# Start-up rework of the q/k projections: split query-weight load, key-weight remainder moved to the Pool engine, and reordered passes for the second sequence pair

A Trainium2 kernel in raw Bass, reviewed for correctness before it was run.

## The reference

~~~python
import numpy as np
import jax
import jax.numpy as jnp
def _softmax(x, axis=-1):
    return jax.nn.softmax(x, axis=axis)
def _gelu(x):
    return jax.nn.gelu(x, approximate=True)
def _silu(x):
    return jax.nn.silu(x)
def _sigmoid(x):
    return jax.nn.sigmoid(x)
def _layernorm(x, axis=-1, eps=1e-05):
    m = jnp.mean(x, axis=axis, keepdims=True)
    v = jnp.var(x, axis=axis, keepdims=True)
    return (x - m) / jnp.sqrt(v + eps)
def _scatter_add(tgt, idx, src, axis=0):
    return tgt.at[idx].add(src)
def _segment_sum(src, seg, n):
    return jax.ops.segment_sum(src, seg, n)
kernel_name = 'mk_seq_postln_d1_jaxref_r8_bedf1a'
def setup_inputs(seed: int=0):
    np.random.seed(seed)
    _w = jnp.asarray
    def _L0_attn_setup():
        import jax, jax.numpy as jnp
        import numpy as np
        HIDDEN = 256
        HEADS = 8
        HEAD_DIM = HIDDEN // HEADS
        EPS = 1e-05
        def _position_thetas(head_dim, scale=10000.0):
            x = jnp.linspace(0.0, 1.0, head_dim // 2)
            thetas = 1.0 / scale ** x
            return jnp.repeat(thetas, 2)
        def _decay_gammas(num_heads):
            x = jnp.linspace(np.log(1 / 32), np.log(1 / 64), num_heads)
            return 1.0 - jnp.exp(x)
        def _decay_mask(n, s, gammas):
            qpos = jnp.arange(n, dtype=jnp.float32)[:, None]
            kpos = jnp.arange(s, dtype=jnp.float32)[None, :]
            dist = qpos - kpos
            dist = jnp.where(dist < 0, jnp.inf, dist)
            return gammas[:, None, None] ** dist[None]
        def _multiply_by_i(x):
            xe = x[..., ::2]
            xo = x[..., 1::2]
            return jnp.stack((-xo, xe), axis=-1).reshape(x.shape)
        def _theta_shift(x, sin, cos):
            return x * cos + _multiply_by_i(x) * sin
        key = jax.random.key(seed)
        ks = jax.random.split(key, 10)
        std = 0.02
        x = jax.random.normal(ks[0], (2, 512, HIDDEN), dtype=jnp.float32)
        def lin(k):
            return jax.random.normal(k, (HIDDEN, HIDDEN), dtype=jnp.float32) * std
        return {'x': x, 'w_q': lin(ks[1]), 'b_q': jnp.zeros((HIDDEN,), jnp.float32), 'w_k': lin(ks[2]), 'b_k': jnp.zeros((HIDDEN,), jnp.float32), 'w_v': lin(ks[3]), 'b_v': jnp.zeros((HIDDEN,), jnp.float32), 'w_g': lin(ks[4]), 'b_g': jnp.zeros((HIDDEN,), jnp.float32), 'w_o': lin(ks[5]), 'b_o': jnp.zeros((HIDDEN,), jnp.float32), 'gn_weight': jnp.ones((HIDDEN,), jnp.float32), 'gn_bias': jnp.zeros((HIDDEN,), jnp.float32)}
    _L0_attn_in = _L0_attn_setup()
    def _L0_ffn_setup():
        import jax, jax.numpy as jnp
        import numpy as np
        E, H, I = (8, 256, 512)
        TOP_K = 1
        B, S = (1, 256)
        key = jax.random.key(seed)
        ks = jax.random.split(key, 7)
        std = 0.02
        return {'hidden_states': jax.random.normal(ks[0], (B, S, H), dtype=jnp.float32), 'router_w': jax.random.normal(ks[1], (E, H), dtype=jnp.float32) * std, 'gate_up_proj': jax.random.normal(ks[2], (E, H, 2 * I), dtype=jnp.float32) * std, 'down_proj': jax.random.normal(ks[3], (E, I, H), dtype=jnp.float32) * std, 'shared_gate_w': jax.random.normal(ks[4], (H, I), dtype=jnp.float32) * std, 'shared_up_w': jax.random.normal(ks[5], (H, I), dtype=jnp.float32) * std, 'shared_down_w': jax.random.normal(ks[6], (I, H), dtype=jnp.float32) * std}
    _L0_ffn_in = _L0_ffn_setup()
    _d = {'L0_attn_x': _L0_attn_in['x'], 'L0_attn_w_q': _L0_attn_in['w_q'], 'L0_attn_b_q': _L0_attn_in['b_q'], 'L0_attn_w_k': _L0_attn_in['w_k'], 'L0_attn_b_k': _L0_attn_in['b_k'], 'L0_attn_w_v': _L0_attn_in['w_v'], 'L0_attn_b_v': _L0_attn_in['b_v'], 'L0_attn_w_g': _L0_attn_in['w_g'], 'L0_attn_b_g': _L0_attn_in['b_g'], 'L0_attn_w_o': _L0_attn_in['w_o'], 'L0_attn_b_o': _L0_attn_in['b_o'], 'L0_attn_gn_weight': _L0_attn_in['gn_weight'], 'L0_attn_gn_bias': _L0_attn_in['gn_bias'], 'L0_ffn_router_w': _L0_ffn_in['router_w'], 'L0_ffn_gate_up_proj': _L0_ffn_in['gate_up_proj'], 'L0_ffn_down_proj': _L0_ffn_in['down_proj'], 'L0_ffn_shared_gate_w': _L0_ffn_in['shared_gate_w'], 'L0_ffn_shared_up_w': _L0_ffn_in['shared_up_w'], 'L0_ffn_shared_down_w': _L0_ffn_in['shared_down_w']}
    _x0 = _d['L0_attn_x']
    _d['L0_attn_x'] = jax.random.normal(jax.random.fold_in(jax.random.key(seed), 1), (16, 256, 256), dtype=_x0.dtype)
    del _x0
    return _d
def reference(L0_attn_x, L0_attn_w_q, L0_attn_b_q, L0_attn_w_k, L0_attn_b_k, L0_attn_w_v, L0_attn_b_v, L0_attn_w_g, L0_attn_b_g, L0_attn_w_o, L0_attn_b_o, L0_attn_gn_weight, L0_attn_gn_bias, L0_ffn_router_w, L0_ffn_gate_up_proj, L0_ffn_down_proj, L0_ffn_shared_gate_w, L0_ffn_shared_up_w, L0_ffn_shared_down_w):
    def _L0_attn_ref(x, w_q, b_q, w_k, b_k, w_v, b_v, w_g, b_g, w_o, b_o, gn_weight, gn_bias):
        import jax, jax.numpy as jnp
        import numpy as np
        HIDDEN = 256
        HEADS = 8
        HEAD_DIM = HIDDEN // HEADS
        EPS = 1e-05
        def _position_thetas(head_dim, scale=10000.0):
            x = jnp.linspace(0.0, 1.0, head_dim // 2)
            thetas = 1.0 / scale ** x
            return jnp.repeat(thetas, 2)
        def _decay_gammas(num_heads):
            x = jnp.linspace(np.log(1 / 32), np.log(1 / 64), num_heads)
            return 1.0 - jnp.exp(x)
        def _decay_mask(n, s, gammas):
            qpos = jnp.arange(n, dtype=jnp.float32)[:, None]
            kpos = jnp.arange(s, dtype=jnp.float32)[None, :]
            dist = qpos - kpos
            dist = jnp.where(dist < 0, jnp.inf, dist)
            return gammas[:, None, None] ** dist[None]
        def _multiply_by_i(x):
            xe = x[..., ::2]
            xo = x[..., 1::2]
            return jnp.stack((-xo, xe), axis=-1).reshape(x.shape)
        def _theta_shift(x, sin, cos):
            return x * cos + _multiply_by_i(x) * sin
        B, N, _ = x.shape
        q = x @ w_q + b_q
        k = x @ w_k + b_k
        v = x @ w_v + b_v
        g = x @ w_g + b_g
        def split(t):
            return t.reshape(B, N, HEADS, HEAD_DIM).transpose(0, 2, 1, 3)
        q, k, v = (split(q), split(k), split(v))
        thetas = _position_thetas(HEAD_DIM)
        pos = jnp.arange(N, dtype=jnp.float32)[:, None] * thetas[None, :]
        sin = jnp.sin(pos)[None, None]
        cos = jnp.cos(pos)[None, None]
        q = _theta_shift(q, sin, cos)
        k = _theta_shift(k, sin, cos)
        gammas = _decay_gammas(HEADS)
        mask = _decay_mask(N, N, gammas)
        scale = HEAD_DIM ** 0.5
        sim = jnp.einsum('bhnd,bhsd->bhns', q, k / scale) * mask[None]
        ret = jnp.einsum('bhns,bhsd->bhnd', sim, v)
        ret = ret.transpose(0, 2, 1, 3).reshape(B, N, HIDDEN)
        r = ret.reshape(B, N, HEADS, HEAD_DIM)
        mean = r.mean(axis=-1, keepdims=True)
        var = r.var(axis=-1, keepdims=True)
        r = (r - mean) / jnp.sqrt(var + EPS)
        ret = r.reshape(B, N, HIDDEN) * gn_weight + gn_bias
        gate = jax.nn.silu(g) * ret
        return gate @ w_o + b_o
    def _L0_ffn_ref(hidden_states, router_w, gate_up_proj, down_proj, shared_gate_w, shared_up_w, shared_down_w):
        import jax, jax.numpy as jnp
        import numpy as np
        E, H, I = (8, 256, 512)
        TOP_K = 1
        B, S = (1, 256)
        orig_shape = hidden_states.shape
        x = hidden_states.reshape(-1, H)
        T = x.shape[0]
        logits = x @ router_w.T
        top_vals, top_idx = jax.lax.top_k(logits, TOP_K)
        scores = jnp.full_like(logits, -jnp.inf)
        scores = scores.at[jnp.arange(T)[:, None], top_idx].set(top_vals)
        scores = jax.nn.sigmoid(scores.astype(jnp.float32)).astype(logits.dtype)
        xr = x[None, :, :] * scores.T[:, :, None]
        gate_up = jnp.einsum('eth,ehf->etf', xr, gate_up_proj)
        gate, up = jnp.split(gate_up, 2, axis=-1)
        routed = jnp.einsum('etf,efh->eth', up * jax.nn.silu(gate), down_proj)
        routed_sum = routed.sum(axis=0)
        shared = jax.nn.silu(x @ shared_gate_w) * (x @ shared_up_w) @ shared_down_w
        return (shared + routed_sum).reshape(orig_shape)
    x = L0_attn_x
    x = _layernorm(x + _L0_attn_ref(x, L0_attn_w_q, L0_attn_b_q, L0_attn_w_k, L0_attn_b_k, L0_attn_w_v, L0_attn_b_v, L0_attn_w_g, L0_attn_b_g, L0_attn_w_o, L0_attn_b_o, L0_attn_gn_weight, L0_attn_gn_bias), axis=-1)
    x = _layernorm(x + _L0_ffn_ref(x, L0_ffn_router_w, L0_ffn_gate_up_proj, L0_ffn_down_proj, L0_ffn_shared_gate_w, L0_ffn_shared_up_w, L0_ffn_shared_down_w), axis=-1)
    return x
_drawn_inputs = setup_inputs
def setup_inputs(seed=0):
    import zlib
    import numpy as np
    out = dict(_drawn_inputs(seed))
    spreads = {'L0_attn_b_q': (0.0, 0.409),
     'L0_attn_b_k': (0.0, 0.1),
     'L0_attn_b_v': (0.0, 0.1),
     'L0_attn_b_g': (0.0, 0.441),
     'L0_attn_b_o': (0.0, 0.1),
     'L0_attn_gn_weight': (1.0, 0.6),
     'L0_attn_gn_bias': (0.0, 0.8)}
    factors = {'L0_ffn_router_w': 6.642,
     'L0_ffn_gate_up_proj': 6.261,
     'L0_ffn_down_proj': 6.254,
     'L0_ffn_shared_gate_w': 8.0,
     'L0_ffn_shared_up_w': 8.0,
     'L0_ffn_shared_down_w': 8.0}
    for name, (base, spread) in spreads.items():
        noise = np.random.default_rng([zlib.crc32(name.encode()), seed]).standard_normal(out[name].shape)
        drawn = base * np.exp(spread * noise) if base else spread * noise
        out[name] = jnp.asarray(drawn.astype(out[name].dtype))
    for name, factor in factors.items():
        out[name] = (out[name] * factor).astype(out[name].dtype)
    return out
~~~

## The kernel before

This version passed the check below.

Parts that the change does not touch are left out, as marked.

~~~python
from contextlib import ExitStack
import numpy as np
import concourse.bass as bass
from concourse import mybir
F32 = mybir.dt.float32
F32R = mybir.dt.float32r
I32 = mybir.dt.int32
ALU = mybir.AluOpType
ACT = mybir.ActivationFunctionType
X = mybir.AxisListType.X
P = 128
SEQS, SEQ, D = 16, 256, 256
HEADS = 8
HD = D // HEADS
HALF = HD // 2
PAIRS = SEQS // 2
TOK = 2 * SEQ
TILES = TOK // P
NTILE = SEQS * SEQ // P
KT = D // P
EXPERTS, FF = 8, 512
FT = FF // P
SLOTS = NTILE + EXPERTS - 1
TOKENS = SEQS * SEQ
EARLY = NTILE - TILES - (EXPERTS - 1)
ROWS = 5
BLANKS = 5
OUTS = 4
TURNS = 8
RESTS = 3
LAST = SLOTS - 1
HALF_FF = FF // 2
PARTED = {3: (0, 1), 4: (2, 3), 5: (4, 5), 6: (6, 7)}
SEATS = (EXPERTS - 1) * TOKENS + SLOTS * P
SEAT = 3
EPS = 1e-5
N_IN = 8
ROUTE = 13
PASSES = ((0, 0), (0, 1), (1, 0))
def build(nc, x, w_q, b_q, w_k, b_k, w_v, b_v, w_g, b_g, w_o, b_o, gn_w, gn_b, router_w,
          gate_up, down, sh_gate, sh_up, sh_down, x_t, rotation, squares, token_seats, free_seats, out):
    ctx = ExitStack()
    with ctx:
        def scratch(name, shape, dt=F32):
            return nc.dram_tensor(name, shape, dt, kind="Internal").ap()
        def f32(ap):
            return ap.bitcast(F32)
        def tensors(stack):
            return lambda name, shape, dt=F32: stack.enter_context(nc.sbuf_tensor(name, shape, dt))
# ... lines 50 to 189 left out
        duo = [ctx.enter_context(nc.psum_tensor(f"duo{i}", [P, 2, 512], F32)) for i in range(4)]
        def sim_duo(a, j):
            return (duo[0], duo[1], duo[3])[j % 3] if a == PAIRS - 1 else duo[j % 2]
        def sim_ring(a):
            return 3 if a == PAIRS - 1 else 2
        def q_k_bank(t, s):
            if t == 0:
                return duo[3 - s // 2][:, s % 2, :]
# ... lines 198 to 206 left out
        def x1T_duo(f):
            return duo[0] if f == PAIRS - 2 else x1_duo(f)
        def xT_of(t):
            return x1T if t == 1 else xT
        def new(name):
            return ctx.enter_context(nc.semaphore(name))
        class sig:
            ident_in = new("ident_in")
            first_in = new("first_in")
            bias_in = new("bias_in")
            bias_g_in = new("bias_g_in")
            c_in = new("c_in")
            r_in = new("r_in")
            wq_in = new("wq_in")
            wk_in = new("wk_in")
            wv_in = new("wv_in")
            wg_in = new("wg_in")
            warm_ok = new("warm_ok")
            raw_in = new("raw_in")
            w_hi = new("w_hi")
            w_lo = new("w_lo")
            center = new("center")
            blank_ok = new("blank_ok")
            rot_in = [new(f"rot_in{i}") for i in range(4)]
            xin = new("xin")
            xres_in = new("xres_in")
            xT_hi = new("xT_hi")
            xT_lo = new("xT_lo")
            qk_ps = new("qk_ps")
            prod_ok = new("prod_ok")
            turned_ok = new("turned_ok")
            swap_ok = new("swap_ok")
            v_ps = new("v_ps")
            v_ok = new("v_ok")
# ... lines 241 to 370 left out
        def _(sp):
# ... lines 372 to 383 left out
            sp.dma_start(bias_g[:, :], b_g.rearrange("(p k) -> p k", k=KT)).then_inc(sig.bias_g_in, 16)
            sp.wait_ge(sig.xT_lo, KT)
            sp.wait_ge(sig.qk_ps, 1)
            sp.dma_start(x_in[:, :, :], x_t[1].rearrange("p (k n) -> p k n", k=KT)).then_inc(sig.xin, 16)
            sp.wait_ge(sig.rot_in[3], 16)
# ... lines 389 to 413 left out
            def step(t):
                if t and has(t + 1):
                    sp.wait_ge(sig.xT_lo, KT * (t + 1))
                    sp.dma_start(x_in[:, :, :], x_t[t + 1].rearrange("p (k n) -> p k n", k=KT)).then_inc(sig.xin, 16)
                if t - 1 in PARTED:
# ... lines 419 to 507 left out
                        sp.wait_ge(sig.plan_ok, 4)
                        sp.wait_ge(sig.scat, 16 * NTILE)
                    for _ in range(2):
                        if ahead < SLOTS:
                            seat_load(ahead)
                            ahead += 1
            for s in (SLOTS - 2, SLOTS - 1):
                landed(sp, s)
        @block.scalar
        def _(act):
            def k_rows(w):
                return w.rearrange("(k p) n -> p k n", p=P)
            act.dma_start(raw_qk[:, 0, :, :], k_rows(w_q)).then_inc(sig.wq_in, 16)
            act.dma_start(raw_qk[:, 1, :, :], k_rows(w_k)).then_inc(sig.wk_in, 16)
            act.dma_start(raw_vg[:, :, 0:D], k_rows(w_v)).then_inc(sig.wv_in, 16)
            act.dma_start(raw_vg[:, :, D:2 * D], k_rows(w_g)).then_inc(sig.wg_in, 16)
            act.wait_ge(sig.zero_ok, 1)
            nc.scalar.activation(warm[:, :], minus_half[:, 0:1], ACT.Silu).then_inc(sig.warm_ok, 1)
            def x_hi(t):
                for k in range(KT):
                    act.wait_ge(sig.xin, 16 * (t + 1))
                    if t > 1:
                        act.wait_ge(sig.g_ps, KT * (t if t > 2 else t - 1))
                        act.wait_ge(sig.qk_ps, 4 * (t if t > 2 else t - 1))
                    nc.scalar.activation(xT_of(t)[:, 0, k, :], x_in[:, k, :], ACT.Copy).then_inc(sig.xT_hi, 1)
            x_hi(0)
            for side, landed_ in enumerate((sig.wq_in, sig.wk_in)):
                act.wait_ge(landed_, 16)
                nc.scalar.activation(wqk[:, side, 0, :, :], raw_qk[:, side, :, :], ACT.Copy).then_inc(sig.w_hi, 1)
            act.wait_ge(sig.center, 4)
            nc.scalar.activation(wvg[:, 0, :, 0:D], raw_vg[:, :, 0:D], ACT.Copy).then_inc(sig.w_hi, 1)
            act.wait_ge(sig.wg_in, 16)
            nc.scalar.activation(wvg[:, 0, :, D:2 * D], raw_vg[:, :, D:2 * D], ACT.Copy).then_inc(sig.w_hi, 1)
            def off_diagonal(a, j):
                act.wait_ge(sig.s_ps, 8 * a + j + 1)
                act.wait_ge(sig.av_ps, at(4 * a + j // 2 - 1))
                nc.scalar.activation(sims[:, j % 4, :, 1, :], sim_duo(a, j)[:, :, P:2 * P], ACT.Copy)\
                    .then_inc(sig.s_off, 1)
            def ret_copy(a, g):
                act.wait_ge(sig.av_ps, 4 * a + 2 * g + 2)
# ... lines 548 to 554 left out
            def x1_hi(f):
                for k in range(KT):
# ... lines 557 to 559 left out
                    if f == 0:
                        act.wait_ge(sig.g_ps, KT * 2)
                        act.wait_ge(sig.qk_ps, 4 * 2)
                    nc.scalar.activation(x1T[:, 0, k, :], x1T_duo(f)[:, k, :], ACT.Copy).then_inc(sig.x1T_hi, 1)
            def gate_act(t, parts=range(KT)):
# ... lines 565 to 606 left out
            def expert_hi(e):
                act.wait_ge(sig.egu_in[e], 16)
                if e < 2:
                    act.wait_ge(sig.g_ps, KT * PAIRS)
                    act.wait_ge(sig.xT_lo, KT * PAIRS)
                elif e < 4:
                    act.wait_ge(sig.av_ps, 4 * PAIRS)
# ... lines 614 to 619 left out
                nc.scalar.activation(w_gu_hi[:, e, :, :], w_gu[:, e, :, :], ACT.Copy).then_inc(sig.ew_hi, 1)
            def down_top(e):
                act.wait_ge(sig.dn_raw_in, 16 * (e + 1))
                if e:
                    act.wait_ge(sig.dn_top_out, 16 * e)
                    act.wait_ge(sig.dn_low_ok, e)
                nc.scalar.activation(dn_top[:, :], dn_raw[:, :], ACT.Copy).then_inc(sig.dn_top_ok, 1)
            def later_weights_hi():
                act.wait_ge(sig.raw_in, 16 * 3)
                nc.scalar.activation(wsgu[:, :, 0, :, :], raw_gu[:, :, :, :], ACT.Copy).then_inc(sig.w_hi, 1)
                nc.scalar.activation(wr[:, :, 0, :], raw_r[:, :, :], ACT.Copy).then_inc(sig.w_hi, 1)
                act.wait_ge(sig.c_in, 16 * 4)
                act.wait_ge(sig.w_lo, 4)
                nc.scalar.activation(wo_s[:, 0, :, :], wo[:, :, :], ACT.Copy).then_inc(sig.w_hi, 1)
            x_hi(1)
            gate_act(0)
            for t in range(1, PAIRS + 2):
                a, f = t - 1, t - 2
                if has(a) and t != 2:
                    for j in range(6):
                        off_diagonal(a, j)
                        if t == 1 and j == 1:
                            later_weights_hi()
                    ret_copy(a, 0)
                    for j in range(6, 8):
# ... lines 645 to 698 left out
                if has(a) and t < PAIRS:
                    y_scaled(a)
                    if in_parts(a):
                        y_top(a)
                    if t == 3:
                        expert_hi(EXPERTS - 2)
                    if t in PARTED and len(PARTED[t]) > 1:
                        down_top(PARTED[t][1])
                    if t == 1:
                        act.wait_ge(sig.r_in, 16 * N_IN)
                        for n, exact in enumerate((before, ones)):
                            nc.scalar.activation(exact[:, :], x1[:, 0, n * P:(n + 1) * P], ACT.Copy).then_inc(sig.counts_ok, 1)
                        act.wait_ge(sig.w_lo, 4)
                        nc.scalar.activation(wsd_s[:, 0, :, :], wsd[:, :, :], ACT.Copy).then_inc(sig.wsd_hi, 1)
            act.wait_ge(sig.gu_ps, 2 * FT * PAIRS)
            act.wait_ge(sig.dn_top_out, 16 * EXPERTS)
            for e in range(4):
                act.dma_start(f32(w_dn[:, e, :, :]).rearrange("p f d -> p (f d)"), dn_hi_d[P * e:P * (e + 1), :])\
                    .then_inc(sig.edn_in, 16)
            def rows_hi(s):
                if is_slot(s):
                    act.wait_ge(sig.xsT_ps, at(s + 1))
                    act.wait_ge(sig.eg_ps, at(2 * s))
                    nc.scalar.activation(xsT[:, 0, :, :], duo[3][:, 0, 0:D].rearrange("p (k n) -> p k n", k=KT),
                                         ACT.Copy).then_inc(sig.xsT_hi, 1)
# ... lines 724 to 737 left out
            for part in range(2):
                cols = slice(HALF_FF * part, HALF_FF * (part + 1))
                act.wait_ge(sig.eg_ps, 2 * LAST + 2 * part + 1)
                nc.scalar.activation(e_act[:, cols], last_gu(part)[:, 0, cols], ACT.Silu,
                                     scale=f32(seat[:, LAST, :])[:, 2:3]).then_inc(sig.e_act_ok, 1)
            for part in range(2):
                act.wait_ge(sig.ehT_ps, LAST + 1 + part)
                nc.scalar.activation(last_hi[:, 2 * part:2 * part + 2, :], last_turned(part), ACT.Copy)\
                    .then_inc(sig.ehT_ok, 1)
        @block.gpsimd
        def _(pool):
            nc.gpsimd.memset(minus_half[:, :], -0.5).then_inc(sig.zero_ok, 1)
            nc.gpsimd.memset(minus_one[:, :], -1.0).then_inc(sig.zero_ok, 1)
            nc.gpsimd.memset(inv_e[:, :], float(np.exp(-1.0))).then_inc(sig.zero_ok, 1)
            pool.wait_ge(sig.blank_ok, 1)
            pool.dma_start(xz_d[TOKENS:TOKENS + 1, :], y[0:1, 0:2, :].rearrange("p q d -> p (q d)"))\
                .then_inc(sig.zrow_out, 16)
            def turn(t, g):
                pool.wait_ge(sig.swap_ok, 2 * t + g + 1)
                pool.wait_ge(sig.prod_ok, 4 * t + 2 * g + 2)
                nc.gpsimd.tensor_tensor(turned[:, g, :, :], turned[:, g, :, :], swapped[:, g, :, :], ALU.add)\
                    .then_inc(sig.turned_ok, 1)
            def second_x_lo():
                for k in range(KT):
                    pool.wait_ge(sig.xT_hi, KT + k + 1)
                    nc.gpsimd.tensor_tensor(xT_of(1)[:, 1, k, :], x_in[:, k, :], f32(xT_of(1)[:, 0, k, :]), ALU.subtract)\
                        .then_inc(sig.xT_lo, 1)
            def group_rstd(a):
                pool.wait_ge(sig.var_ok, 2 * a + 2)
                nc.gpsimd.tensor_scalar(var_e[:, :], var[:, :], EPS, None, ALU.add).then_inc(sig.eps_ok, 1)
                pool.wait_ge(sig.eps_ok, a + 1)
                pool.wait_ge(sig.rn_ok, 2 * a)
                for i in range(2):
                    half = slice(16 * i, 16 * i + 16)
                    nc.gpsimd.tensor_tensor(rstd[:, half], var_e[:, half], minus_half[:, half], ALU.pow)\
                        .then_inc(sig.rstd_ok, 1)
            def residual(a):
                pool.wait_ge(sig.c_in, 16 * 4)
                pool.wait_ge(sig.xres_in, 16 * (a + 1))
                nc.gpsimd.tensor_tensor(x_res[:, :, :], x_res[:, :, :], over(bias_o[:, :], TILES),
                                        ALU.add).then_inc(sig.xb_ok, 1)
            def norm_scales(f):
                pool.wait_ge(sig.mv_ok, TILES * (f + 1))
                nc.gpsimd.tensor_scalar(ln_e[:, :], mv[:, :, 1], EPS, None, ALU.add).then_inc(sig.lne_ok, 1)
                nc.gpsimd.tensor_tensor(nm[:, :], mv[:, :, 0], minus_one[:, :], ALU.mult).then_inc(sig.nm_ok, 1)
                pool.wait_ge(sig.lne_ok, f + 1)
                pool.wait_ge(sig.x1_ok, TILES * f)
                nc.gpsimd.tensor_tensor(ln_r[:, :], ln_e[:, :], minus_half[:, 0:TILES], ALU.pow)\
                    .then_inc(sig.lnr_ok, 1)
                pool.wait_ge(sig.nm_ok, f + 1)
                pool.wait_ge(sig.lnr_ok, f + 1)
                nc.gpsimd.tensor_tensor(nmr[:, :], nm[:, :], ln_r[:, :], ALU.mult).then_inc(sig.nmr_ok, 1)
            def expert_rest(e, n):
                pool.wait_ge(sig.ew_hi, n)
                nc.gpsimd.tensor_tensor(w_gu[:, e, :, :].bitcast(F32R), w_gu[:, e, :, :], f32(w_gu_hi[:, e, :, :]),
                                        ALU.subtract).then_inc(sig.ew_lo2, 1)
            def shared_down_rest():
                pool.wait_ge(sig.wsd_hi, 1)
# ... lines 796 to 803 left out
            def seat_scores(p):
# ... lines 805 to 809 left out
                pool.wait_ge(sig.route, ROUTE * p + 2)
                nc.gpsimd.tensor_tensor(powed[:, :], inv_e[:, :], top[:, :], ALU.pow).then_inc(sig.pow_ok, 1)
                pool.wait_ge(sig.pow_ok, p + 1)
                nc.gpsimd.tensor_scalar(powed1[:, :], powed[:, :], 1.0, None, ALU.add).then_inc(sig.pow1_ok, 1)
                pool.wait_ge(sig.pow1_ok, p + 1)
                nc.gpsimd.tensor_tensor(f32(stage[:, :, :])[:, :, 2], powed1[:, :], minus_one[:, :], ALU.pow)\
# ... lines 816 to 875 left out
            def slot_rstd(s):
                b = slice(s % 2, s % 2 + 1)
                pool.wait_ge(sig.mv2_ok, s + 1)
                nc.gpsimd.tensor_scalar(ln2_e[:, b], mv2[:, s % 2, 1:2], EPS, None, ALU.add).then_inc(sig.lne2_ok, 1)
                pool.wait_ge(sig.lne2_ok, s + 1)
                if s > 1:
# ... lines 882 to 904 left out
        def _(dve):
            def x_lo(t):
                for k in range(KT):
                    dve.wait_ge(sig.xT_hi, KT * t + k + 1)
                    nc.vector.tensor_tensor(xT_of(t)[:, 1, k, :], x_in[:, k, :], f32(xT_of(t)[:, 0, k, :]), ALU.subtract)\
                        .then_inc(sig.xT_lo, 1)
            def products(t, s):
                side, g = s % 2, s // 2
                dve.wait_ge(sig.qk_ps, 4 * t + ((1, 3, 2, 4)[s] if t == 0 else s + 1))
                if has(t - 1):
                    dve.wait_ge(sig.s_ps, 8 * (t - 1) + 4 * (g + 1))
# ... lines 916 to 1013 left out
            def expert_lo(e, n):
                dve.wait_ge(sig.ew_hi, n)
                nc.vector.tensor_tensor(w_gu[:, e, :, :].bitcast(F32R), w_gu[:, e, :, :], f32(w_gu_hi[:, e, :, :]),
                                        ALU.subtract).then_inc(sig.ew_lo, 1)
            def shared_weights_lo():
                dve.wait_ge(sig.w_hi, 5)
                nc.vector.tensor_tensor(wsgu[:, :, 1, :, :], raw_gu[:, :, :, :], f32(wsgu[:, :, 0, :, :]), ALU.subtract)\
                    .then_inc(sig.w_lo, 1)
            def later_weights_lo():
                dve.wait_ge(sig.w_hi, 7)
                nc.vector.tensor_tensor(wr[:, :, 1, :], raw_r[:, :, :], f32(wr[:, :, 0, :]), ALU.subtract)\
                    .then_inc(sig.w_lo, 1)
                nc.vector.tensor_tensor(wo_s[:, 1, :, :], wo[:, :, :], f32(wo_s[:, 0, :, :]), ALU.subtract)\
                    .then_inc(sig.w_lo, 1)
            def last_products(f):
                shared_product(f, 0)
# ... lines 1030 to 1035 left out
            def counted(first_, add):
                nc.vector.tensor_tensor(count[:, :], start[:, TILES, :], region[:, :], ALU.subtract).then_inc(sig.plan, 1)
                dve.wait_ge(sig.plan, first_ + 1)
                nc.vector.tensor_scalar(count_up[:, :], count[:, :], float(add), None, ALU.add).then_inc(sig.plan, 1)
# ... lines 1040 to 1068 left out
            def plan_counts():
# ... lines 1070 to 1074 left out
                nc.vector.tensor_tensor(early_n[:, 1:EXPERTS], early_end[:, 1:EXPERTS], early_end[:, 0:EXPERTS - 1],
                                        ALU.subtract).then_inc(sig.plan, 1)
                dve.wait_ge(sig.plan, 19)
                nc.vector.tensor_tensor(count[:, :], slots_f[:, :], early_n[:, :], ALU.subtract).then_inc(sig.plan, 1)
                nc.vector.tensor_tensor(skip[:, 0:EXPERTS - 1], early_n[:, 1:EXPERTS], slots_f[:, 0:EXPERTS - 1],
                                        ALU.subtract).then_inc(sig.plan, 1)
                dve.wait_ge(sig.plan, 21)
                nc.vector.tensor_tensor_scan(slot_end[:, :], count[:, :], zero[:, :], 0.0, ALU.add, ALU.add)\
# ... lines 1083 to 1135 left out
                dve.wait_ge(sig.route, at(ROUTE * p + 10))
                nc.vector.tensor_tensor(spot[:, :, :], ranks, start[:, 0:TILES, :], ALU.add).then_inc(sig.route, 1)
                dve.wait_ge(sig.route, at(ROUTE * p + 11))
                dve.wait_ge(sig.hot_ok, at(p + 1))
                nc.vector.tensor_tensor(spot[:, :, :], spot[:, :, :], f32(hot[:, :, :]), ALU.mult).then_inc(sig.route, 1)
                dve.wait_ge(sig.route, at(ROUTE * p + 12))
                nc.vector.tensor_reduce(place[:, :], spot[:, :, :], X, ALU.add).then_inc(sig.route, 1)
                dve.wait_ge(sig.route, at(ROUTE * p + 13))
                dve.wait_ge(sig.scat, at(16 * TILES * p))
                nc.vector.tensor_copy(place_i[:, :], place[:, :]).then_inc(sig.place_ok, 1)
            nc.vector.memset(y[:, 0:2, :], 0.0).then_inc(sig.blank_ok, 1)
            x_lo(0)
            def rest_of_qk(side):
                dve.wait_ge(sig.w_hi, side + 1)
                nc.vector.tensor_tensor(wqk[:, side, 1, :, :], raw_qk[:, side, :, :], f32(wqk[:, side, 0, :, :]),
                                        ALU.subtract).then_inc(sig.w_lo, 1)
            rest_of_qk(0)
            def rest_of_vg(n, cols):
                dve.wait_ge(sig.w_hi, n)
                nc.vector.tensor_tensor(wvg[:, 1, :, cols], raw_vg[:, :, cols], f32(wvg[:, 0, :, cols]), ALU.subtract)\
                    .then_inc(sig.w_lo, 1)
            dve.wait_ge(sig.first_in, 16 * 2)
            products(0, 0)
            rest_of_qk(1)
            dve.wait_ge(sig.wv_in, 16)
            dve.wait_ge(sig.bias_in, 16)
            v_heads = raw_vg[:, :, 0:D].rearrange("p k (h d) -> p k h d", d=HD)
            b_heads = bias_v[:, :].rearrange("p (h d) -> p h d", d=HD)
            nc.vector.tensor_reduce(mean_v[:, :, :], v_heads, X, ALU.add).then_inc(sig.center, 1)
            nc.vector.tensor_reduce(mean_b[:, :], b_heads, X, ALU.add).then_inc(sig.center, 1)
            dve.wait_ge(sig.center, 2)
            for k in range(KT):
                nc.vector.scalar_tensor_tensor(out=v_heads[:, k], in0=each(mean_v[:, k, :], HD), scalar=-1.0 / HD,
                                               in1=v_heads[:, k], op0=ALU.mult, op1=ALU.add).then_inc(sig.center, 1)
            products(0, 1)
            rest_of_vg(3, slice(0, D))
            nc.vector.scalar_tensor_tensor(out=b_heads, in0=each(mean_b[:, :], HD), scalar=-1.0 / HD,
                                           in1=b_heads, op0=ALU.mult, op1=ALU.add).then_inc(sig.center, 1)
            swap(0, 0)
            rest_of_vg(4, slice(D, 2 * D))
            products(0, 2)
            dve.wait_ge(sig.center, 5)
# ... lines 1178 to 1287 left out
            def rows_lo(s):
                if is_slot(s):
                    dve.wait_ge(sig.xsT_hi, at(s + 1))
                    nc.vector.tensor_tensor(xsT[:, 1, :, :], duo[3][:, 0, 0:D].rearrange("p (k n) -> p k n", k=KT),
                                            f32(xsT[:, 0, :, :]), ALU.subtract).then_inc(sig.xsT_lo, 1)
            def slot_act(s):
                dve.wait_ge(sig.eg_ps, 2 * s + 2)
# ... lines 1295 to 1299 left out
            def hidden_lo(s):
# ... lines 1301 to 1303 left out
                nc.vector.tensor_tensor(ehT_lo[:, :, :], duo[2][:, 0, :].rearrange("p (f n) -> p f n", f=FT),
                                        f32(ehT[:, :, :]), ALU.subtract).then_inc(sig.ehT_low_ok, 1)
            def slot_sum(s):
                dve.wait_ge(sig.ed_ps, s + 1)
# ... lines 1308 to 1331 left out
            def slot_norm(s):
                dve.wait_ge(sig.mv2_ok, s + 1)
                dve.wait_ge(sig.lnr2_ok, s + 1)
                nc.vector.tensor_scalar(of[:, s % OUTS, :], of[:, s % OUTS, :], mv2[:, s % 2, 0:1],
                                        ln2_r[:, s % 2:s % 2 + 1], ALU.subtract, ALU.mult).then_inc(sig.of_ok, 1)
            rows_lo(0)
            shared_sum(PAIRS - 1, 1)
# ... lines 1339 to 1367 left out
        def _(pe):
            mm = nc.tensor.matmul
            def three(out_, left, right, kt, start=True, stop=True):
                for k in range(kt):
                    for n, (a, b) in enumerate(PASSES):
                        last = mm(out_, left(a, k), right(b, k), start=start and k == 0 and n == 0,
                                  stop=stop and k == kt - 1 and n == len(PASSES) - 1)
                return last
            def project(t, s):
                side, g = s % 2, s // 2
                if t == 0 and s == 0:
                    pe.wait_ge(sig.xin, 16)
                    pe.wait_ge(sig.wq_in, 16)
                    for k in range(KT):
                        last = mm(q_k_bank(t, s), raw_qk[:, 0, k, P * g:P * (g + 1)], x_in[:, k, :],
                                  start=k == 0, stop=k == KT - 1)
                    last.then_inc(sig.qk_ps, 1)
                    return
                if t == 0:
                    pe.wait_ge(sig.xT_hi, KT)
                    pe.wait_ge(sig.w_hi, side + 1)
                    for n, (a, b) in enumerate(PASSES):
                        if n == 1:
                            pe.wait_ge(sig.xT_lo, KT)
                        if n == 2:
                            pe.wait_ge(sig.w_lo, side + 1)
                        for k in range(KT):
                            last = mm(q_k_bank(t, s), wqk[:, side, a, k, P * g:P * (g + 1)], xT_of(t)[:, b, k, :],
                                      start=n + k == 0, stop=n == len(PASSES) - 1 and k == KT - 1)
                    last.then_inc(sig.qk_ps, 1)
                    return
                pe.wait_ge(sig.xT_lo, KT * (t + 1))
                if t == 2:
                    pe.wait_ge(sig.retT_ok, 2 * t)
                    if s > 1:
                        pe.wait_ge(sig.z_ok, s - 1)
                elif s < 2:
                    pe.wait_ge(sig.prod_ok, 4 * (t - 1) + 2)
                    pe.wait_ge(sig.z_ok, at(2 * (t - 2) + s + 1))
                    if t == 1:
                        pe.wait_ge(sig.gate_ok, s + 1)
                else:
                    pe.wait_ge(sig.prod_ok, 4 * t + s - 1)
                three(q_k_bank(t, s), lambda part, k: wqk[:, side, part, k, P * g:P * (g + 1)],
                      lambda part, k: xT_of(t)[:, part, k, :], KT).then_inc(sig.qk_ps, 1)
            def similarities(a, quad):
                b, g = quad % 2, quad // 2
                pe.wait_ge(sig.turned_ok, 2 * a + g + 1)
                if quad == 0:
                    pe.wait_ge(sig.v_ok, 2 * (a + 1))
                    if a > 1:
                        pe.wait_ge(sig.gate_ok, KT * (a + 1))
                    pe.wait_ge(sig.h_ok, at(FT * (a - 1)))
                if quad == 1 and a == PAIRS - 1:
                    pe.wait_ge(sig.z_ok, 2 * a)
                for kb in range(2):
                    key = SEQ * b + P * kb
                    for i in range(4):
                        j = 2 * quad + i // 2
                        if kb == 0 and i % 2 == 0 and j >= sim_ring(a):
                            pe.wait_ge(sig.s_diag, 8 * a + j + 1 - sim_ring(a))
                        rows = slice(HD * i, HD * (i + 1))
                        last = mm(sim_duo(a, j)[:, i % 2, SEQ * kb:SEQ * kb + SEQ - P * kb],
                                  turned[rows, g, 1, key:key + P], turned[rows, g, 0, key:SEQ * (b + 1)],
                                  start=True, stop=True)
                        if kb and i % 2:
                            last.then_inc(sig.s_ps, 1)
            def values(a, n):
# ... lines 1436 to 1444 left out
                for kb in range(2):
                    for i in range(4):
                        ring, half = (2 * n + i // 2) % 4, i % 2
                        lo = SEQ * b + P * kb
                        rhs = sims[:, ring, half, 0:2, :] if kb == 0 else sims[:, ring, half, 2:3, :]
                        last = mm(duo[2][HD * i:HD * (i + 1), g, lo:SEQ * (b + 1)],
                                  v[:, 2 * b + kb, HD * (4 * g + i):HD * (4 * g + i + 1)],
                                  rhs.rearrange("p b q -> p (b q)"), start=(kb == 0), stop=(kb == 1),
                                  skip_group_check=True)
                last.then_inc(sig.av_ps, 1)
            def first_v():
                def passes(q, chosen):
                    for n in chosen:
                        a, b = PASSES[n]
                        for k in range(KT):
                            last = mm(duo[0][:, q // 2, D * (q % 2):D * (q % 2 + 1)], xT[:, a, k, q * P:(q + 1) * P],
                                      wvg[:, b, k, 0:D], start=n + k == 0, stop=n == 1 and k == KT - 1)
                    return last
                pe.wait_ge(sig.w_hi, 3)
                passes(0, (0, 2))
                passes(2, (0, 2))
                pe.wait_ge(sig.w_lo, 3)
                for q in range(0, TILES, 2):
                    passes(q, (1,))
                    passes(q + 1, (0, 2, 1)).then_inc(sig.v_ps, 1)
            def v_project(t):
                if t == 0:
                    first_v()
                    return
                pe.wait_ge(sig.xT_lo, KT * (t + 1))
                pe.wait_ge(sig.s_diag, 8 * t)
                for q in range(TILES):
                    last = three(duo[0][:, q // 2, D * (q % 2):D * (q % 2 + 1)],
                                 lambda part, k: xT_of(t)[:, part, k, q * P:(q + 1) * P],
                                 lambda part, k: wvg[:, part, k, 0:D], KT)
                    if q % 2:
                        last.then_inc(sig.v_ps, 1)
            def gate_project(t, parts=range(KT)):
                if t == 0:
                    pe.wait_ge(sig.w_lo, 4)
                    pe.wait_ge(sig.prod_ok, 2)
                for n in parts:
                    if t == 1:
                        pe.wait_ge(sig.retT_ok, 2)
                        pe.wait_ge(sig.gate_ok, KT + n)
                    three(gate_bank(t, n), lambda part, k: wvg[:, part, k, D + P * n:D + P * (n + 1)],
                          lambda part, k: xT_of(t)[:, part, k, :], KT).then_inc(sig.g_ps, 1)
            def ret_transposes(a):
                pe.wait_ge(sig.ident_in, 16 * 2)
                pe.wait_ge(sig.retT_ok, 2 * (a + 1))
                pe.wait_ge(sig.s_diag, 8 * (a + 1))
                if has(a + 1):
# ... lines 1497 to 1519 left out
                        for k in range(KT):
                            last = turn_tile(k, q)
                            if q == TILES - 1:
                                last.then_inc(sig.x1T_ps, 1)
                else:
                    for k in range(KT):
                        for q in range(TILES):
                            last = turn_tile(k, q)
                        last.then_inc(sig.x1T_ps, 1)
            def router(f):
                pe.wait_ge(sig.x1T_lo, KT * (f + 1))
                if f == 0:
                    pe.wait_ge(sig.w_lo, 6)
                    pe.wait_ge(sig.r_in, 16 * N_IN)
                for k in range(KT):
                    for part in range(2):
                        last = mm(x1_duo(f)[0:2 * EXPERTS, 0, :], wr[:, k, :, :].rearrange("p h e -> p (h e)"),
                                  x1T[:, part, k, :], start=k + part == 0, stop=k + part == KT)
                last.then_inc(sig.lgT_ps, 1)
            def gate_up_shared(f, j, i):
                if i == 0:
                    if j < 2:
                        if has(f + 2):
                            if j == 0:
                                pe.wait_ge(sig.v_ok, 2 * (f + 3))
# ... lines 1545 to 1560 left out
            def rank(f):
# ... lines 1562 to 1566 left out
                mm(x1_duo(f)[:, 1, 2 * w:3 * w], before[:, :], flat, start=True, stop=True)
                mm(x1_duo(f)[:, 1, 3 * w:4 * w], ones[:, :], flat, start=True, stop=True).then_inc(sig.rank_ps, 1)
            def y_transposes(a):
                pe.wait_ge(sig.rn_ok, 2 * (a + 1))
# ... lines 1571 to 1583 left out
            def shared_down(f, half):
                def down_part(q, parts):
                    if h_parts(f):
                        for n in parts:
                            for m, (a, b) in enumerate(PASSES):
                                left = hT_lo(n) if a else hT_hi[:, n, :]
                                last = mm(duo[2][:, q // 2, D * (q % 2):D * (q % 2 + 1)], left[:, q * P:(q + 1) * P],
                                          wsd_s[:, b, n, :], start=n + m == 0, stop=n == FT - 1 and m == len(PASSES) - 1)
                        return last
                    for n in parts:
                        last = mm(duo[2][:, q // 2, D * (q % 2):D * (q % 2 + 1)], hT[:, n, q * P:(q + 1) * P],
                                  wsd[:, n, :], start=(n == 0), stop=(n == FT - 1))
                    return last
# ... lines 1597 to 1608 left out
                    down_part(1, range(FT)).then_inc(sig.dn_ps, 1)
                else:
                    down_part(2, [FT - 1])
                    if f == PAIRS - 1:
                        slot_transposes(0)
                    down_part(3, range(FT)).then_inc(sig.dn_ps, 1)
            def output(a):
                pe.wait_ge(sig.c_in, 16 * 4)
                pe.wait_ge(sig.yT_ok, KT * (a + 1))
                if in_parts(a):
                    pe.wait_ge(sig.yT_rest, KT * a)
                    if a == 1:
                        pe.wait_ge(sig.w_lo, 7)
                for q in range(TILES):
                    if in_parts(a):
                        halves = (yT_hi, yT_lo)
                        last = three(duo[3][:, q // 2, D * (q % 2):D * (q % 2 + 1)],
                                     lambda part, k: halves[part][:, k, q * P:(q + 1) * P],
                                     lambda part, k: wo_s[:, part, k, :], KT)
                    else:
                        for k in range(KT):
                            last = mm(duo[3][:, q // 2, D * (q % 2):D * (q % 2 + 1)], yT[:, k, q * P:(q + 1) * P],
                                      wo[:, k, :], start=(k == 0), stop=(k == KT - 1))
                    if q % 2:
                        last.then_inc(sig.o_ps, 1)
# ... lines 1634 to 1638 left out
            for n in range(BLANKS):
                mm(duo[0][:, 0, 0:D], blank[:, 0:P], blank[:, 0:D], start=True, stop=True)
            for s in (0, 2, 1, 3):
                project(0, s)
# ... lines 1643 to 1836 left out
_INS = ["L0_attn_x", "L0_attn_w_q", "L0_attn_b_q", "L0_attn_w_k", "L0_attn_b_k", "L0_attn_w_v", "L0_attn_b_v",
# ... lines 1838 to 1840 left out
def kernel(**inputs):
# ... lines 1842 to 1845 left out
    def give(name, a):
        arrays[name] = a
        args.append(nc.dram_tensor(name, a.shape, mybir.dt.from_np(a.dtype), kind="ExternalInput").ap())
# ... lines 1849 to 1863 left out
    args.append(nc.dram_tensor("out_rows", (TOKENS + 2 * EXPERTS * P, D), F32, kind="ExternalOutput").ap())
# ... lines 1865 to 1868 left out
~~~

## The change

The change shortens the start of the kernel. The query weights arrive in two column halves, so the first projection can begin once the half it reads is there. The low part of the key weights is computed on the Pool engine under its own semaphore `wk_lo`, which relieves the Vector queue, and every later `w_lo` count drops by one. The first projection of pair 1 runs its two passes over the high part of x before it waits for the low part.

~~~diff
--- before.py
+++ after.py
@@ -224,8 +224,9 @@
             warm_ok = new("warm_ok")
             raw_in = new("raw_in")
             w_hi = new("w_hi")
             w_lo = new("w_lo")
+            wk_lo = new("wk_lo")
             center = new("center")
             blank_ok = new("blank_ok")
             rot_in = [new(f"rot_in{i}") for i in range(4)]
             xin = new("xin")
@@ -516,9 +517,11 @@
         @block.scalar
         def _(act):
             def k_rows(w):
                 return w.rearrange("(k p) n -> p k n", p=P)
-            act.dma_start(raw_qk[:, 0, :, :], k_rows(w_q)).then_inc(sig.wq_in, 16)
+            for g in range(2):
+                cols = slice(P * g, P * (g + 1))
+                act.dma_start(raw_qk[:, 0, :, cols], k_rows(w_q)[:, :, cols]).then_inc(sig.wq_in, 16)
             act.dma_start(raw_qk[:, 1, :, :], k_rows(w_k)).then_inc(sig.wk_in, 16)
             act.dma_start(raw_vg[:, :, 0:D], k_rows(w_v)).then_inc(sig.wv_in, 16)
             act.dma_start(raw_vg[:, :, D:2 * D], k_rows(w_g)).then_inc(sig.wg_in, 16)
             act.wait_ge(sig.zero_ok, 1)
@@ -530,10 +533,13 @@
                         act.wait_ge(sig.g_ps, KT * (t if t > 2 else t - 1))
                         act.wait_ge(sig.qk_ps, 4 * (t if t > 2 else t - 1))
                     nc.scalar.activation(xT_of(t)[:, 0, k, :], x_in[:, k, :], ACT.Copy).then_inc(sig.xT_hi, 1)
             x_hi(0)
-            for side, landed_ in enumerate((sig.wq_in, sig.wk_in)):
-                act.wait_ge(landed_, 16)
+            for side in range(2):
+                if side:
+                    act.wait_ge(sig.wk_in, 16)
+                else:
+                    act.wait_ge(sig.wq_in, 16 * 2)
                 nc.scalar.activation(wqk[:, side, 0, :, :], raw_qk[:, side, :, :], ACT.Copy).then_inc(sig.w_hi, 1)
             act.wait_ge(sig.center, 4)
             nc.scalar.activation(wvg[:, 0, :, 0:D], raw_vg[:, :, 0:D], ACT.Copy).then_inc(sig.w_hi, 1)
             act.wait_ge(sig.wg_in, 16)
@@ -628,9 +634,10 @@
                 act.wait_ge(sig.raw_in, 16 * 3)
                 nc.scalar.activation(wsgu[:, :, 0, :, :], raw_gu[:, :, :, :], ACT.Copy).then_inc(sig.w_hi, 1)
                 nc.scalar.activation(wr[:, :, 0, :], raw_r[:, :, :], ACT.Copy).then_inc(sig.w_hi, 1)
                 act.wait_ge(sig.c_in, 16 * 4)
-                act.wait_ge(sig.w_lo, 4)
+                act.wait_ge(sig.w_lo, 3)
+                act.wait_ge(sig.wk_lo, 1)
                 nc.scalar.activation(wo_s[:, 0, :, :], wo[:, :, :], ACT.Copy).then_inc(sig.w_hi, 1)
             x_hi(1)
             gate_act(0)
             for t in range(1, PAIRS + 2):
@@ -707,9 +714,10 @@
                     if t == 1:
                         act.wait_ge(sig.r_in, 16 * N_IN)
                         for n, exact in enumerate((before, ones)):
                             nc.scalar.activation(exact[:, :], x1[:, 0, n * P:(n + 1) * P], ACT.Copy).then_inc(sig.counts_ok, 1)
-                        act.wait_ge(sig.w_lo, 4)
+                        act.wait_ge(sig.w_lo, 3)
+                        act.wait_ge(sig.wk_lo, 1)
                         nc.scalar.activation(wsd_s[:, 0, :, :], wsd[:, :, :], ACT.Copy).then_inc(sig.wsd_hi, 1)
             act.wait_ge(sig.gu_ps, 2 * FT * PAIRS)
             act.wait_ge(sig.dn_top_out, 16 * EXPERTS)
             for e in range(4):
@@ -751,8 +759,11 @@
             nc.gpsimd.memset(inv_e[:, :], float(np.exp(-1.0))).then_inc(sig.zero_ok, 1)
             pool.wait_ge(sig.blank_ok, 1)
             pool.dma_start(xz_d[TOKENS:TOKENS + 1, :], y[0:1, 0:2, :].rearrange("p q d -> p (q d)"))\
                 .then_inc(sig.zrow_out, 16)
+            pool.wait_ge(sig.w_hi, 2)
+            nc.gpsimd.tensor_tensor(wqk[:, 1, 1, :, :], raw_qk[:, 1, :, :], f32(wqk[:, 1, 0, :, :]), ALU.subtract)\
+                .then_inc(sig.wk_lo, 1)
             def turn(t, g):
                 pool.wait_ge(sig.swap_ok, 2 * t + g + 1)
                 pool.wait_ge(sig.prod_ok, 4 * t + 2 * g + 2)
                 nc.gpsimd.tensor_tensor(turned[:, g, :, :], turned[:, g, :, :], swapped[:, g, :, :], ALU.add)\
@@ -1144,20 +1155,17 @@
                 dve.wait_ge(sig.scat, at(16 * TILES * p))
                 nc.vector.tensor_copy(place_i[:, :], place[:, :]).then_inc(sig.place_ok, 1)
             nc.vector.memset(y[:, 0:2, :], 0.0).then_inc(sig.blank_ok, 1)
             x_lo(0)
-            def rest_of_qk(side):
-                dve.wait_ge(sig.w_hi, side + 1)
-                nc.vector.tensor_tensor(wqk[:, side, 1, :, :], raw_qk[:, side, :, :], f32(wqk[:, side, 0, :, :]),
-                                        ALU.subtract).then_inc(sig.w_lo, 1)
-            rest_of_qk(0)
+            dve.wait_ge(sig.w_hi, 1)
+            nc.vector.tensor_tensor(wqk[:, 0, 1, :, :], raw_qk[:, 0, :, :], f32(wqk[:, 0, 0, :, :]),
+                                    ALU.subtract).then_inc(sig.w_lo, 1)
             def rest_of_vg(n, cols):
                 dve.wait_ge(sig.w_hi, n)
                 nc.vector.tensor_tensor(wvg[:, 1, :, cols], raw_vg[:, :, cols], f32(wvg[:, 0, :, cols]), ALU.subtract)\
                     .then_inc(sig.w_lo, 1)
             dve.wait_ge(sig.first_in, 16 * 2)
             products(0, 0)
-            rest_of_qk(1)
             dve.wait_ge(sig.wv_in, 16)
             dve.wait_ge(sig.bias_in, 16)
             v_heads = raw_vg[:, :, 0:D].rearrange("p k (h d) -> p k h d", d=HD)
             b_heads = bias_v[:, :].rearrange("p (h d) -> p h d", d=HD)
@@ -1389,15 +1397,22 @@
                     for n, (a, b) in enumerate(PASSES):
                         if n == 1:
                             pe.wait_ge(sig.xT_lo, KT)
                         if n == 2:
-                            pe.wait_ge(sig.w_lo, side + 1)
+                            if side:
+                                pe.wait_ge(sig.wk_lo, 1)
+                            else:
+                                pe.wait_ge(sig.w_lo, 1)
                         for k in range(KT):
                             last = mm(q_k_bank(t, s), wqk[:, side, a, k, P * g:P * (g + 1)], xT_of(t)[:, b, k, :],
                                       start=n + k == 0, stop=n == len(PASSES) - 1 and k == KT - 1)
                     last.then_inc(sig.qk_ps, 1)
                     return
-                pe.wait_ge(sig.xT_lo, KT * (t + 1))
+                early_high = t == 1 and s == 0
+                if early_high:
+                    pe.wait_ge(sig.xT_hi, KT * 2)
+                else:
+                    pe.wait_ge(sig.xT_lo, KT * (t + 1))
                 if t == 2:
                     pe.wait_ge(sig.retT_ok, 2 * t)
                     if s > 1:
                         pe.wait_ge(sig.z_ok, s - 1)
@@ -1407,8 +1422,17 @@
                     if t == 1:
                         pe.wait_ge(sig.gate_ok, s + 1)
                 else:
                     pe.wait_ge(sig.prod_ok, 4 * t + s - 1)
+                if early_high:
+                    for n, (a, b) in enumerate(((0, 0), (1, 0), (0, 1))):
+                        for k in range(KT):
+                            if b:
+                                pe.wait_ge(sig.xT_lo, KT + k + 1)
+                            last = mm(q_k_bank(t, s), wqk[:, side, a, k, P * g:P * (g + 1)], xT_of(t)[:, b, k, :],
+                                      start=n + k == 0, stop=n == 2 and k == KT - 1)
+                    last.then_inc(sig.qk_ps, 1)
+                    return
                 three(q_k_bank(t, s), lambda part, k: wqk[:, side, part, k, P * g:P * (g + 1)],
                       lambda part, k: xT_of(t)[:, part, k, :], KT).then_inc(sig.qk_ps, 1)
             def similarities(a, quad):
                 b, g = quad % 2, quad // 2
@@ -1462,9 +1486,9 @@
                     return last
                 pe.wait_ge(sig.w_hi, 3)
                 passes(0, (0, 2))
                 passes(2, (0, 2))
-                pe.wait_ge(sig.w_lo, 3)
+                pe.wait_ge(sig.w_lo, 2)
                 for q in range(0, TILES, 2):
                     passes(q, (1,))
                     passes(q + 1, (0, 2, 1)).then_inc(sig.v_ps, 1)
             def v_project(t):
@@ -1480,9 +1504,9 @@
                     if q % 2:
                         last.then_inc(sig.v_ps, 1)
             def gate_project(t, parts=range(KT)):
                 if t == 0:
-                    pe.wait_ge(sig.w_lo, 4)
+                    pe.wait_ge(sig.w_lo, 3)
                     pe.wait_ge(sig.prod_ok, 2)
                 for n in parts:
                     if t == 1:
                         pe.wait_ge(sig.retT_ok, 2)
@@ -1528,9 +1552,9 @@
                         last.then_inc(sig.x1T_ps, 1)
             def router(f):
                 pe.wait_ge(sig.x1T_lo, KT * (f + 1))
                 if f == 0:
-                    pe.wait_ge(sig.w_lo, 6)
+                    pe.wait_ge(sig.w_lo, 5)
                     pe.wait_ge(sig.r_in, 16 * N_IN)
                 for k in range(KT):
                     for part in range(2):
                         last = mm(x1_duo(f)[0:2 * EXPERTS, 0, :], wr[:, k, :, :].rearrange("p h e -> p (h e)"),
@@ -1617,9 +1641,9 @@
                 pe.wait_ge(sig.yT_ok, KT * (a + 1))
                 if in_parts(a):
                     pe.wait_ge(sig.yT_rest, KT * a)
                     if a == 1:
-                        pe.wait_ge(sig.w_lo, 7)
+                        pe.wait_ge(sig.w_lo, 6)
                 for q in range(TILES):
                     if in_parts(a):
                         halves = (yT_hi, yT_lo)
                         last = three(duo[3][:, q // 2, D * (q % 2):D * (q % 2 + 1)],
~~~

## The check

The check is the build for the chip, then a run in the instruction-level simulator with its race detector on. The run must end, and the outputs must be finite and agree with the reference within bounds. The ways it can end:

A. it passes
B. a data race: two accesses to the same memory (SBUF, PSUM or DRAM) that nothing orders, a PSUM bank conflict among them
C. a semaphore race: a wait that different increments can meet, or an increment or clear that is not ordered with a wait and can change what the wait sees
D. deadlock or hang: instructions wait on each other for ever, whether the build finds the cycle, the simulator stops, or the run times out
E. NaN or inf turns up in an output or on the way
F. wrong values: finite, but they differ from the reference by more than the check allows
G. a read of memory that was never written or still holds another tile's data, or an access out of bounds
H. the build refuses the kernel: no space, an operand or instruction that the hardware rules do not allow, or a check of the builder such as low-precision accumulation
I. the chip stops the program with an error

## The review, before the run

**Split load of w_q (least trusted).** ACT now issues two DMAs back to back, for `cols` 0:128 and 128:256. Both end in `.then_inc(sig.wq_in, 16)`, so the total is 32. Nothing between them waits.

There are two waiters.
- ACT's `act.wait_ge(sig.wq_in, 16 * 2)` needs the whole total, so only one set of increments can meet it. This one is safe.
- PE in `project(0, 0)` still has `pe.wait_ge(sig.wq_in, 16)`. It then reads `raw_qk[:, 0, k, P * g:P * (g + 1)]` with g = 0, which is the first DMA's half.

The author means "16 = first half landed". Nothing makes that true. The Trainium skill, "DMA: Bandwidth & Descriptors", says a DMA's +16 is the sum of increments from up to 16 engines that finish independently. It says completion is not FIFO per issuing engine, and that two in-flight DMAs sharing one semaphore can satisfy a partial wait early.

With 128 partitions outermost, each half uses all 16 engines. A count of 16 can be 10 from the first DMA and 6 from the second. Even with whole-DMA increments, the second alone could meet the wait. PE would then read columns 0:128 while they may still be in flight.

The old code had one DMA on `wq_in`, so 16 was its full count. The neighbours follow that rule: `wk_in`, `wv_in`, `wg_in` and four `rot_in` semaphores are separate. Visible shared ones are waited in full, such as `first_in` at `16 * 2` and `c_in` at `16 * 4`. A race detector should report this wait as one that different increments can meet. It passes only if DMAs of one queue are taken to complete in order.

**Shapes of the halves.** Source and destination are both [128, 2, 128] with 512-byte runs, and together they cover `raw_qk[:, 0]`. Safe.

**wk_lo on Pool.** Pool waits `w_hi` ≥ 2, which ACT raises after `wk_in`. Both inputs are therefore ordered before the subtract.
- PE reads `wqk[:, 1, 1]` in pass n == 2 after `pe.wait_ge(sig.wk_lo, 1)`.
- ACT's path to `w_hi` = 2 needs only `zero_ok`, x and the weights. Pool raises `zero_ok` before it blocks, and `blank_ok` comes from an early DVE memset. There is no cycle.
- Pool already writes such remainders in `second_x_lo`, so the operand form is not new.

**w_lo renumbering.** DVE now gives wq = 1, v = 2, g = 3, shared = 4, router = 5, wo = 6.
- `first_v` waits 2, `gate_project(0)` waits 3, `router(0)` waits 5 and `output(1)` waits 6. All match.
- The two ACT waits that were 4 became `w_lo` 3 plus `wk_lo` 1, which covers the same four operations before `wo_s` and `wsd_s` are written.
- A wait in the omitted lines that relied on DVE having read `raw_qk[:, 1]` cannot be seen. It is a small residual risk.

**early_high, t = 1, s = 0.** `xT_hi` ≥ 4 means both halves of `x_hi(1)` are written. `wqk[:, 0, 1]` is ready because `project(0, 2)` already waited `w_lo` 1 on PE.
- The low waits are `KT + k + 1` = 3 and 4. DVE gives 1 and 2, and Pool's `second_x_lo` gives 3 and 4.
- Pool's pair follows DVE's: SP waits `xT_lo` ≥ `KT` before loading `x_t[1]`, ACT converts that, and Pool waits on `xT_hi`.
- DVE cannot add 5 early, because `x_t[2]` is loaded after `xT_lo` = 4.
- The bank waits `prod_ok`, `z_ok` and `gate_ok` still precede the first matmul.

**PSUM and numerics.** `start` is set only at n + k == 0 and `stop` only at n == 2, k == 1. The same three products are summed in another order, so the effect is rounding only.

**Deadlock.** No new wait depends on later work of its own engine, and every new count is reachable.

Chances: A 13%, B 7%, C 74%, D 2%, E 0.5%, F 1%, G 1.5%, H 0.5%, I 0.5%.

Forecast: C

## The result

The version failed with a semaphore race.

~~~text
SemaphoreRace: PE (I-5999) waits for semaphore $106 wq_in >= 16, which can be met by Activation (I-1442) (incremented it to 16) and also by Activation (I-1443) (incremented it to 32): on hardware the wait may pass after either.
~~~

## The repair

A later version passed the same check. Against the failing version:

~~~diff
--- before.py
+++ after.py
@@ -211,19 +211,19 @@
         def new(name):
             return ctx.enter_context(nc.semaphore(name))
         class sig:
             ident_in = new("ident_in")
             first_in = new("first_in")
             bias_in = new("bias_in")
             bias_g_in = new("bias_g_in")
             c_in = new("c_in")
             r_in = new("r_in")
-            wq_in = new("wq_in")
+            wq_in = [new(f"wq_in{g}") for g in range(2)]
             wk_in = new("wk_in")
             wv_in = new("wv_in")
             wg_in = new("wg_in")
             warm_ok = new("warm_ok")
             raw_in = new("raw_in")
             w_hi = new("w_hi")
             w_lo = new("w_lo")
             wk_lo = new("wk_lo")
             center = new("center")
@@ -514,37 +514,38 @@
                             ahead += 1
             for s in (SLOTS - 2, SLOTS - 1):
                 landed(sp, s)
         @block.scalar
         def _(act):
             def k_rows(w):
                 return w.rearrange("(k p) n -> p k n", p=P)
             for g in range(2):
                 cols = slice(P * g, P * (g + 1))
-                act.dma_start(raw_qk[:, 0, :, cols], k_rows(w_q)[:, :, cols]).then_inc(sig.wq_in, 16)
+                act.dma_start(raw_qk[:, 0, :, cols], k_rows(w_q)[:, :, cols]).then_inc(sig.wq_in[g], 16)
             act.dma_start(raw_qk[:, 1, :, :], k_rows(w_k)).then_inc(sig.wk_in, 16)
             act.dma_start(raw_vg[:, :, 0:D], k_rows(w_v)).then_inc(sig.wv_in, 16)
             act.dma_start(raw_vg[:, :, D:2 * D], k_rows(w_g)).then_inc(sig.wg_in, 16)
             act.wait_ge(sig.zero_ok, 1)
             nc.scalar.activation(warm[:, :], minus_half[:, 0:1], ACT.Silu).then_inc(sig.warm_ok, 1)
             def x_hi(t):
                 for k in range(KT):
                     act.wait_ge(sig.xin, 16 * (t + 1))
                     if t > 1:
                         act.wait_ge(sig.g_ps, KT * (t if t > 2 else t - 1))
                         act.wait_ge(sig.qk_ps, 4 * (t if t > 2 else t - 1))
                     nc.scalar.activation(xT_of(t)[:, 0, k, :], x_in[:, k, :], ACT.Copy).then_inc(sig.xT_hi, 1)
             x_hi(0)
             for side in range(2):
                 if side:
                     act.wait_ge(sig.wk_in, 16)
                 else:
-                    act.wait_ge(sig.wq_in, 16 * 2)
+                    act.wait_ge(sig.wq_in[0], 16)
+                    act.wait_ge(sig.wq_in[1], 16)
                 nc.scalar.activation(wqk[:, side, 0, :, :], raw_qk[:, side, :, :], ACT.Copy).then_inc(sig.w_hi, 1)
             act.wait_ge(sig.center, 4)
             nc.scalar.activation(wvg[:, 0, :, 0:D], raw_vg[:, :, 0:D], ACT.Copy).then_inc(sig.w_hi, 1)
             act.wait_ge(sig.wg_in, 16)
             nc.scalar.activation(wvg[:, 0, :, D:2 * D], raw_vg[:, :, D:2 * D], ACT.Copy).then_inc(sig.w_hi, 1)
             def off_diagonal(a, j):
                 act.wait_ge(sig.s_ps, 8 * a + j + 1)
                 act.wait_ge(sig.av_ps, at(4 * a + j // 2 - 1))
                 nc.scalar.activation(sims[:, j % 4, :, 1, :], sim_duo(a, j)[:, :, P:2 * P], ACT.Copy)\
@@ -1379,19 +1380,19 @@
                 for k in range(kt):
                     for n, (a, b) in enumerate(PASSES):
                         last = mm(out_, left(a, k), right(b, k), start=start and k == 0 and n == 0,
                                   stop=stop and k == kt - 1 and n == len(PASSES) - 1)
                 return last
             def project(t, s):
                 side, g = s % 2, s // 2
                 if t == 0 and s == 0:
                     pe.wait_ge(sig.xin, 16)
-                    pe.wait_ge(sig.wq_in, 16)
+                    pe.wait_ge(sig.wq_in[0], 16)
                     for k in range(KT):
                         last = mm(q_k_bank(t, s), raw_qk[:, 0, k, P * g:P * (g + 1)], x_in[:, k, :],
                                   start=k == 0, stop=k == KT - 1)
                     last.then_inc(sig.qk_ps, 1)
                     return
                 if t == 0:
                     pe.wait_ge(sig.xT_hi, KT)
                     pe.wait_ge(sig.w_hi, side + 1)
                     for n, (a, b) in enumerate(PASSES):
~~~

## Why

**The fault.** The change splits one load of `w_q` into two. In the loop `for g in range(2):` each trip issues `act.dma_start(raw_qk[:, 0, :, cols], k_rows(w_q)[:, :, cols]).then_inc(sig.wq_in, 16)`. Trip g = 0 fills columns 0:128 and trip g = 1 fills columns 128:256. The two DMAs are issued back to back with no wait between them, so both can be in flight, and both add 16 to `wq_in`.

In `project(0, 0)` PE still runs `pe.wait_ge(sig.wq_in, 16)`. It then reads `raw_qk[:, 0, k, P * g:P * (g + 1)]` with g = 0, which only the first DMA writes. That wait line is unchanged. Before the change one DMA raised `wq_in`, so 16 was the full total and the wait was exact. Now the total is 32 and 16 is a partial count.

**How the message arises.** These two DMAs are the only visible increments of `wq_in`. The message names two consecutive Activation instructions, I-1442 and I-1443. By issue order they are trips g = 0 and g = 1.

In the simulated run the first took the semaphore to 16 and the second to 32. The checker does not accept that order as given: the wait "may pass after either". So a count of 16 does not name the one DMA that writes the columns PE reads.

The message counts each DMA as one step of 16. On a real queue the count can also be mixed. The Trainium skill, "DMA: Bandwidth & Descriptors", says the 16 are contributed by engines that finish independently, so part of each DMA can make up 16.

ACT's wait, `act.wait_ge(sig.wq_in, 16 * 2)`, was sound. Only both DMAs together reach 32.

**The repair.** Four places work together:
- the declaration becomes `wq_in = [new(f"wq_in{g}") for g in range(2)]`;
- each half raises its own semaphore through `.then_inc(sig.wq_in[g], 16)`;
- PE waits `pe.wait_ge(sig.wq_in[0], 16)`;
- ACT waits on both, `sig.wq_in[0]` and `sig.wq_in[1]`, before it copies all of `raw_qk[:, 0]`.

For PE, 16 is again the full count of the one DMA that writes what it reads. This is a cure and not a silencing: the wait now names the producer. It also keeps the early start that the split was for. ACT's two waits follow from the new declaration and cure nothing by themselves.

Raising PE's wait to `16 * 2` on the shared semaphore would also make it exact, but would give up that early start (not run).

**What has nothing to do with it.** The Pool subtract with `wk_lo`, the lowered `w_lo` counts and the `early_high` passes are untouched by the repair, and the later version passed with them in place.

**Not settled.** The message reports the wait and nothing after it. No run shows whether PE would have read stale columns, how wrong the result would be, or whether a data-race report on `raw_qk` would have followed.

## On a chip

Yes, it can do harm: PE may multiply by `w_q` columns that have not all landed, and then the first q projection of pair 0 is wrong with no error raised. This rests on a skill page, which says completion is not FIFO per issuing engine and reports stale partitions on trn2 in a test program whose two in-flight DMAs shared a semaphore. How often it would happen in this kernel is not shown.

## The review in hindsight

The review was right. The deciding step was to list the waiters of `wq_in` against its new total of 32 and to follow the PE wait into `project(0, 0)`, although the change leaves that line alone. It asked which DMA each count stands for, and found that "16 = first half landed" had no line behind it.

It also separated the sound waiter from the unsound one, and the message names the unsound one. Its comparison with the neighbours was looser. It said "Visible shared ones are waited in full" with `first_in` and `c_in` as examples, but the lines printed above do not show all their increments, so this could not be checked there. It does not hold of `xin`, which several loads share and which is waited at `16 * (t + 1)`. The forecast did not need it.

## What to carry to other kernels

When one DMA is split into several, find every wait on its semaphore, including waits in lines the change leaves alone. With the parts in flight together on one semaphore, only the full total is exact; giving each part its own semaphore makes a wait for one part exact, as here. Where waits count several DMAs one by one on one semaphore, check that each DMA is issued after a wait that itself follows the earlier one's full count, as SP does for `xin` here by waiting on `xT_lo` before loading `x_t[1]`. Issue order on one queue is not completion order.
